# A change to a kernel

A Trainium2 kernel in raw Bass. Each change is traced through the code before it is run; then its result is given, and at the end why.

## The inputs

From the reference program:

~~~python
kernel_name = 'mk_early_fusion_embed_d1_tok_img768_r4_fc3607'
~~~

The reference program's inputs, by name, type and shape:

~~~text
x: float32 [64, 3, 96, 96]
x_txt: int32 [64, 32]
L0_tok_W: float32 [192, 768]
L0_tok_b: float32 [192]
L0_tok_class_token: float32 [1, 192]
L0_tok_pos_embedding: float32 [37, 192]
L0_txt_tune_ids: int32 [256]
L0_txt_base_weight: float32 [50257, 192]
L0_txt_train_weight: float32 [256, 192]
L0_attn_w_qkv: float32 [576, 192]
L0_attn_b_qkv: float32 [576]
L0_attn_w_proj: float32 [192, 192]
L0_attn_b_proj: float32 [192]
L0_ffn_ln1_g: float32 [192]
L0_ffn_ln1_b: float32 [192]
L0_ffn_qkv_w: float32 [576, 192]
L0_ffn_proj_w: float32 [192, 192]
L0_ffn_proj_b: float32 [192]
L0_ffn_ln2_g: float32 [192]
L0_ffn_ln2_b: float32 [192]
L0_ffn_gate_w: float32 [8, 192]
L0_ffn_gate_b: float32 [8]
L0_ffn_w1: float32 [8, 768, 192]
L0_ffn_b1: float32 [8, 768]
L0_ffn_w2: float32 [8, 192, 768]
L0_ffn_b2: float32 [8, 192]
~~~

## The kernel

This version passes the check below. Parts that the changes do not touch are left out, as marked.

~~~python
from contextlib import ExitStack
import concourse.bass as bass
from concourse import mybir
F32 = mybir.dt.float32
F32R = mybir.dt.float32r
BF16 = mybir.dt.bfloat16
I32 = mybir.dt.int32
U32 = mybir.dt.uint32
ALU = mybir.AluOpType
ACT = mybir.ActivationFunctionType
AX_X = mybir.AxisListType.X
P = 128
BATCH, IMG, TXT = 64, 36, 32
SEQ = 1 + IMG + TXT
TOKENS = BATCH * SEQ
TILES = 36
GROUPS = TILES // 4
ROWS = TILES * P
PAD = ROWS - TOKENS
C = 192
# ... lines 21 to 37 left out
QUEUED = 1 + C
def after(eng, sem, count):
    if not isinstance(count, int) or count > 0:
        eng.wait_ge(sem, count)
# ... lines 42 to 53 left out
    def sb(self, name, shape, dt=F32):
        return self.ctx.enter_context(self.nc.sbuf_tensor(self.phase + name, shape, dt))
    def psum(self, name, shape, dt=F32):
        return self.ctx.enter_context(self.nc.psum_tensor(self.phase + name, shape, dt))
    def sem(self, name):
        self.sems.append(self.nc.alloc_semaphore(self.phase + name))
        return self.sems[-1]
RING = 6
ROUNDS = IMG // 2 // RING
def embed(nc, d, rows_d):
    with ExitStack() as ctx:
        m = Memory(nc, ctx, "emb")
        w = m.sb("tok_w", [P, 6, C])
        patch = [m.sb(f"patch{k}", [P, 6, P]) for k in range(RING)]
        place = m.sb("place", [P, IMG // 2, C])
        bias = m.sb("tok_bias", [P, C])
        emb = [m.sb(f"emb{k}", [P, C]) for k in range(RING)]
        cls = m.sb("cls", [BATCH, 2, C])
        zero = m.sb("zero", [P, C])
        ids = m.sb("ids", [P, 16], I32)
        idf = m.sb("idf", [P, 16])
        tune = m.sb("tune", [P, TUNE], I32)
# ... lines 76 to 82 left out
        row = m.sb("row", [P, 16], I32)
        base = m.sb("base", [P, 16, C])
        train = m.sb("train", [P, 16, C])
        acc = [m.psum(f"emb_acc{k}", [P, 512]) for k in range(RING)]
        w_in, place_in, cls_in, ids_in = (m.sem(x) for x in ("w_in", "place_in", "cls_in", "ids_in"))
        patch_in = [m.sem(f"patch_in{k}") for k in range(RING)]
        place_done, cls_done, zero_done = m.sem("place_done"), m.sem("cls_done"), m.sem("zero_done")
        acc_done, emb_done = m.sem("acc_done"), m.sem("emb_done")
        stored = [m.sem(f"stored{k}") for k in range(RING)]
# ... lines 92 to 95 left out
        with nc.Block() as block:
            @block.sync
            def _(sp):
# ... lines 99 to 104 left out
                for half in range(2):
                    sp.dma_start(place[64 * half:64 * half + 64, :, :],
                                 d["pos"][1 + half:1 + half + 35:2, :].partition_broadcast(64)).then_inc(place_in, 16)
                sp.dma_start(bias[:, :], d["tok_b"].partition_broadcast(P)).then_inc(place_in, 16)
                for k in range(2, RING):
# ... lines 110 to 115 left out
                with sp.Fori(0, ROUNDS - 1) as i:
                    for k in range(RING):
                        sp.wait_ge(acc_done, RING * i + 1 + k)
                        load(RING * i + RING + k, k)
                        store(RING * i + k, k, RING * i + 1 + k)
                for t in range(RING * (ROUNDS - 1), RING * ROUNDS):
                    store(t, t % RING, t + 1)
                for k in range(RING):
# ... lines 124 to 155 left out
            def _(pe):
# ... lines 157 to 163 left out
                for k in range(RING):
                    tile(k, 1, 0)
                with pe.Fori(1, ROUNDS) as i:
                    for k in range(RING):
                        tile(k, i + 1, RING * (i - 1) + k + 1)
            @block.vector
            def _(dve):
# ... lines 171 to 187 left out
                dve.tensor_tensor(place[:, :, :], place[:, :, :],
# ... lines 189 to 192 left out
                def tile(t, k, n, stores):
                    dve.wait_ge(acc_done, n)
                    after(dve, stored[k], stores)
                    dve.tensor_tensor(emb[k][:, :], acc[k][:, 0:C],
                                      place[:, bass.ds(t, 1), :].rearrange("p a c -> p (a c)"),
                                      ALU.add).then_inc(emb_done, 1)
                for k in range(RING):
                    tile(k, k, 1 + k, 0)
                with dve.Fori(1, ROUNDS) as i:
                    for k in range(RING):
                        tile(RING * i + k, k, RING * i + 1 + k, 32 * i)
# ... lines 204 to 242 left out
def first_norm(nc, d, rows_d, h, x_all):
    with ExitStack() as ctx:
# ... lines 245 to 250 left out
        rows_in = [m.sem(f"rows_in{g}") for g in range(GROUPS)]
# ... lines 252 to 254 left out
        with nc.Block() as block:
            @block.sync
            def _(sp):
                sp.dma_start(ident[:, :], d["ident"]).then_inc(ident_in, 16)
                for g in range(GROUPS):
                    sp.dma_start(h[:, 4 * g:4 * g + 4, :],
                                 rows_d[512 * g:512 * g + 512, :].rearrange("(t p) c -> p t c", p=P)).then_inc(rows_in[g], 16)
                for g in range(GROUPS):
# ... lines 263 to 265 left out
            def _(dve):
# ... lines 267 to 274 left out
                def group(g):
                    stats(g)
                    apply(g - 1)
                    hold(dve, xn_done, 4 * g, n.turn)
                    norm_inverse(dve, n, g + 1)
                stats(0)
                norm_inverse(dve, n, 1)
                group(1)
                with dve.Fori(2, GROUPS) as g:
                    group(g)
                apply(GROUPS - 1)
            @block.scalar
            def _(act):
                def group(g):
                    norm_root(act, n, g + 1)
                    act.wait_ge(t_done, g + 1)
                    act.activation(x_all[:, 0, bass.ds(512 * g, 512)], ta[:, :], ACT.Copy).then_inc(ta_out, 1)
                    act.activation(x_all[0:CB, 1, bass.ds(512 * g, 512)], tb[0:CB, :], ACT.Copy).then_inc(tb_out, 1)
                group(0)
                with act.Fori(1, GROUPS) as g:
                    group(g)
            @block.tensor
            def _(pe):
                pe.wait_ge(ident_in, 16)
                def group(g):
                    after(pe, ta_out, g)
                    after(pe, tb_out, g)
                    for k in range(4):
                        pe.wait_ge(xn_done, 4 * g + k + 1)
                        pe.transpose(ta[:, P * k:P * k + P], xn[k][:, 0:P], ident[:, :])
                        mm = pe.transpose(tb[0:CB, P * k:P * k + P], xn[k][:, P:C], ident[:, :])
                    mm.then_inc(t_done, 1)
                group(0)
                with pe.Fori(1, GROUPS) as g:
                    group(g)
# ... lines 310 to 318 left out
def attention(nc, d, parts_d, x_all, ot_all, w_name, bias_name, rope):
    with ExitStack() as ctx:
# ... lines 321 to 379 left out
        with nc.Block() as block:
            @block.sync
            def _(sp):
# ... lines 383 to 431 left out
                run(sp.Fori, pair)
            @block.scalar
            def _(act):
# ... lines 435 to 512 left out
                run(act.Fori, pair)
            @block.gpsimd
            def _(pool):
# ... lines 516 to 538 left out
                with pool.Fori(1, CHUNKS // 2) as i:
# ... lines 540 to 542 left out
            def _(dve):
# ... lines 544 to 571 left out
                def negmax(g, place):
                    dve.wait_ge(s_done, g + 1)
                    half, b2 = place % 2, place // 2
# ... lines 575 to 623 left out
                run(dve.Fori, pair)
# ... lines 625 to 627 left out
            def _(pe):
# ... lines 629 to 710 left out
                run(pe.Fori, pair)
# ... lines 712 to 723 left out
def in_pairs(fori, group):
    group(1, 1)
    group(2, 0)
    with fori(2, GROUPS // 2) as i:
        group(2 * i - 1, 1)
        group(2 * i, 0)
    group(GROUPS - 2, 1)
    group(GROUPS - 1, 0)
def between(nc, d, h, ot_all, x_all, kept_d):
    with ExitStack() as ctx:
# ... lines 734 to 748 left out
        with nc.Block() as block:
            @block.sync
            def _(sp):
                sp.dma_start(wp[:, :, :], d["proj1_w"]).then_inc(w_in, 16)
                load_heads(sp, ots, ots_in, acc_done, ot_all, 0)
                sp.dma_start(ident[:, :], d["ident"]).then_inc(const_in, 16)
                for j, name in enumerate(("ln1_g", "ln1_b")):
                    sp.dma_start(gain[:, j:j + 1], d[name][0:P].rearrange("(p a) -> p a", a=1)).then_inc(const_in, 16)
                    sp.dma_start(gain[0:CB, 2 + j:3 + j], d[name][P:C].rearrange("(p a) -> p a", a=1)).then_inc(const_in, 16)
                def group(g, last=False):
                    if not last:
                        load_heads(sp, ots, ots_in, acc_done, ot_all, g + 1)
                    sp.wait_ge(hp_done, 4 * g + 4)
                    sp.dma_start(kept_d[bass.ds(512 * g, 512), :].rearrange("(t p) c -> p t c", p=P), hp[:, :, :]).then_inc(kept, 16)
                with sp.Fori(0, GROUPS - 1) as g:
                    group(g)
                group(GROUPS - 1, True)
                sp.wait_ge(kept, 16 * GROUPS)
            @block.vector
            def _(dve):
                hs = [hp[:, k, :] for k in range(4)]
                def rows_of(g):
                    return [tile_of(h, 4 * g + k) for k in range(4)]
                def add(g):
                    after(dve, kept, 16 * g)
                    after(dve, y_done, 4 * g)
                    for k in range(4):
                        dve.wait_ge(acc_done, 4 * g + k + 1)
                        dve.tensor_tensor(hs[k], acc[k][:, 0:C], rows_of(g)[k], ALU.add).then_inc(hp_done, 1)
                    norm_stats(dve, n1, hs, g + 1, hp_done)
                    norm_inverse(dve, n1, g + 1)
                def second(g):
                    after(dve, t_done, g)
                    norm_apply(dve, n2, [x[:, :] for x in xn], rows_of(g), g + 1, xn_done)
                def first(g):
                    norm_apply(dve, n1, rows_of(g), hs, g + 1, y_done)
                    after(dve, xn_done, 4 * g)
                    norm_stats(dve, n2, rows_of(g), g + 1, y_done)
                    norm_inverse(dve, n2, g + 1)
                def group(g):
                    add(g)
                    second(g - 1)
                    first(g)
                add(0)
                first(0)
                group(1)
                with dve.Fori(2, GROUPS) as g:
                    group(g)
                second(GROUPS - 1)
            @block.scalar
            def _(act):
                act.wait_ge(const_in, 16 * 5)
                def group(g):
                    norm_root(act, n2, g + 1)
                    if not (isinstance(g, int) and g == GROUPS - 1):
                        norm_root(act, n1, g + 2)
                    act.wait_ge(t_done, g + 1)
                    act.activation(x_all[:, 0, bass.ds(512 * g, 512)], ta[:, :], ACT.Identity, scale=gain[:, 0:1], bias=gain[:, 1:2]).then_inc(t_out, 1)
                    act.activation(x_all[0:CB, 1, bass.ds(512 * g, 512)], tb[0:CB, :], ACT.Identity, scale=gain[0:CB, 2:3], bias=gain[0:CB, 3:4]).then_inc(t_out, 1)
                norm_root(act, n1, 1)
                group(0)
                with act.Fori(1, GROUPS - 1) as g:
                    group(g)
                group(GROUPS - 1)
            @block.tensor
            def _(pe):
                pe.wait_ge(w_in, 16)
                def transposes(g):
                    after(pe, t_out, 2 * g)
                    for k in range(4):
                        pe.wait_ge(xn_done, 4 * g + k + 1)
                        pe.transpose(ta[:, P * k:P * k + P], xn[k][:, 0:P], ident[:, :])
                        mm = pe.transpose(tb[0:CB, P * k:P * k + P], xn[k][:, P:C], ident[:, :])
                    mm.then_inc(t_done, 1)
                def group(g):
                    project_heads(pe, ots, ots_in, acc, acc_done, wp, g + 1, hp_done)
                    transposes(g - 1)
                for g in range(2):
                    project_heads(pe, ots, ots_in, acc, acc_done, wp, g, hp_done)
                pe.wait_ge(const_in, 16 * 5)
                group(1)
                with pe.Fori(2, GROUPS - 1) as g:
# ... lines 831 to 836 stand in the diff
        ident = m.sb("ident", [P, P])
        wp = m.sb("wp", [P, 3, C])
        gain = m.sb("gain", [P, 4])
        gate_a = m.sb("gate_a", [P, EXPERTS])
        gate_c = m.sb("gate_c", [CB, EXPERTS])
        gate_b = m.sb("gate_b", [P, EXPERTS])
        trif = m.sb("trif", [P, P])
        tri = m.sb("tri", [P, P], BF16)
        ones = m.sb("ones", [P, P], BF16)
        eight = m.sb("eight", [P, EXPERTS])
        region = m.sb("region", [P, EXPERTS])
        valid = m.sb("valid", [P, TILES])
        dump = m.sb("dump", [P, TILES, 2])
        ots = [m.sb(f"ots{k}", [P, 3, P]) for k in range(4)]
        xp = m.sb("xp", [P, 4, C])
# ... lines 852 to 859 stand in the diff
        lg = m.sb("lg", [P, 4, EXPERTS])
        v8 = m.sb("v8", [P, 4, EXPERTS])
        i8 = m.sb("i8", [P, 4, EXPERTS], U32)
        idf = m.sb("idf", [P, 4, 2])
        mb = m.sb("mb", [P, 4, EXPERTS], BF16)
        seen_f = m.sb("seen_f", [P, EXPERTS])
        seen = m.sb("seen", [P, EXPERTS], BF16)
# ... lines 867 to 873 stand in the diff
        tb = m.psum("tb", [P, 512])
        lg_ps = m.psum("lg_ps", [P, 512])
        rk_ps = m.psum("rk_ps", [P, 512])
        const_in = m.sem("const_in")
        w_in = m.sem("w_in")
        N_CONST = 14
        ots_in = [m.sem(f"ots_in{k}") for k in range(4)]
        (acc_done, z1_done, xp_done, hk_in, sum_done, z_done, t_done, z_out, lg_done, lg_out, top, pick, seen_done,
         rank_done, slot, prep) = (m.sem(x) for x in (
# ... lines 883 to 889 stand in the diff
            def _(sp):
                def const(dst, src):
                    sp.dma_start(dst, src).then_inc(const_in, 16)
                sp.dma_start(wp[:, :, :], d["proj2_w"]).then_inc(w_in, 16)
                load_heads(sp, ots, ots_in, acc_done, ot_all, 0)
                const(ident[:, :], d["ident"])
                const(result_row[:, :, :], d["result_row"])
                for j, name in enumerate(("ln2_g", "ln2_b")):
                    const(gain[:, j:j + 1], d[name][0:P].rearrange("(p a) -> p a", a=1))
                    const(gain[0:CB, 2 + j:3 + j], d[name][P:C].rearrange("(p a) -> p a", a=1))
                const(gate_a[:, :], d["gate_wT"][0:P, :])
                const(gate_c[:, :], d["gate_wT"][P:C, :])
                const(gate_b[:, :], d["gate_b"].partition_broadcast(P))
                const(trif[:, :], d["tri"])
                const(eight[:, :], d["eight"])
                const(region[:, :], d["region"])
                const(valid[:, :], d["valid"])
                const(dump[:, :, :], d["dump"])
                def group(g, last=False):
                    if not last:
                        load_heads(sp, ots, ots_in, acc_done, ot_all, g + 1)
                    after(sp, sum_done, g)
                    sp.dma_start(hk[:, :, :], kept_d[bass.ds(512 * g, 512), :].rearrange("(t p) c -> p t c", p=P)).then_inc(hk_in, 16)
                group(0)
                with sp.Fori(1, GROUPS - 1) as g:
                    group(g)
                group(GROUPS - 1, True)
            @block.gpsimd
            def _(pool):
                pool.memset(ones[:, :], 1.0).then_inc(prep, 1)
                def send(g, k):
                    pool.wait_ge(z1_done, 3 * g + 3)
                    hold(pool, slot, 4 * g + 4, pool_turn)
                    for j in range(8):
                        z = (z0, z1)[j % 2][k]
# ... lines 925 to 933 stand in the diff
                dve.memset(seen[:, :], 0.0).then_inc(prep, 1)
                xs = [xp[:, k, :] for k in range(4)]
                def rows_and_stats(g):
                    rows = [tile_of(h, 4 * g + k) for k in range(4)]
                    after(dve, z_done, 4 * g)
                    after(dve, sum_done, g)
                    for k in range(4):
                        dve.wait_ge(acc_done, 4 * g + k + 1)
                        dve.tensor_tensor(xs[k], acc[k][:, 0:C], rows[k], ALU.add).then_inc(xp_done, 1)
# ... lines 943 to 949 stand in the diff
                    dve.wait_ge(hk_in, 16 * (g + 1))
                    dve.tensor_tensor(h[:, bass.ds(4 * g, 4), :], hk[:, :, :], xp[:, :, :], ALU.add).then_inc(sum_done, 1)
                def choose(g):
                    dve.wait_ge(lg_done, g + 1)
                    dve.tensor_tensor(lg[:, :, :], lg_ps[:, 0:32].rearrange("p (k e) -> p k e", e=EXPERTS),
                                      gate_b[:, :].unsqueeze(1).to_broadcast([P, 4, EXPERTS]), ALU.add).then_inc(lg_out, 1)
                    hold(dve, lg_out, g + 1, n.turn)
                    for k in range(4):
                        dve.max(v8[:, k, :], lg[:, k, :]).then_inc(top, 1)
                    hold(dve, top, 8 * g + 4, n.turn)
                    for k in range(4):
                        dve.max_index(i8[:, k, :], v8[:, k, :], lg[:, k, :]).then_inc(top, 1)
                    dve.tensor_copy(top2[:, bass.ds(4 * g, 4), :], v8[:, :, 0:2]).then_inc(pick, 1)
                    dve.wait_ge(top, 8 * g + 8)
                    dve.tensor_copy(idf[:, :, :], i8[:, :, 0:2]).then_inc(pick, 1)
                    dve.wait_ge(pick, 5 * g + 2)
                    for j in range(2):
                        dve.tensor_tensor(picked[:, :, j, :], eight[:, :].unsqueeze(1).to_broadcast([P, 4, EXPERTS]),
                                          idf[:, :, j:j + 1].to_broadcast([P, 4, EXPERTS]), ALU.is_equal).then_inc(pick, 1)
                    dve.wait_ge(pick, 5 * g + 4)
                    v = valid[:, bass.ds(4 * g, 4)]
                    dve.tensor_tensor(picked[:, :, :, :].rearrange("p t j e -> p t (j e)"), picked[:, :, :, :].rearrange("p t j e -> p t (j e)"),
                                      v.unsqueeze(2).to_broadcast([P, 4, 16]), ALU.mult).then_inc(pick, 1)
                    dve.wait_ge(pick, 5 * g + 5)
                    after(dve, rank_done, g)
                    dve.tensor_tensor(mb[:, :, :], picked[:, :, 0, :], picked[:, :, 1, :], ALU.add).then_inc(seen_done, 1)
                def place(g, k):
                    dve.wait_ge(seen_done, 2 * g + 1)
                    dve.tensor_reduce(group_sum[:, :], mb[:, :, :].rearrange("p k e -> p e k"), AX_X, ALU.add).then_inc(slot, 1)
                    dve.wait_ge(rank_done, g + 1)
                    dve.tensor_tensor(rank[:, :, :], rk_ps[:, 0:32].rearrange("p (k e) -> p k e", e=EXPERTS),
                                      region[:, :].unsqueeze(1).to_broadcast([P, 4, EXPERTS]), ALU.add).then_inc(slot, 1)
                    dve.wait_ge(slot, 4 * g + 2)
                    dve.tensor_tensor(seen_f[:, :], seen_f[:, :], group_sum[:, :], ALU.add).then_inc(lg_out_2, 1)
                    for j in range(2):
                        dve.tensor_tensor(prod[:, :, j, :], picked[:, :, j, :], rank[:, :, :], ALU.mult).then_inc(prod_done, 1)
# ... lines 986 to 992 stand in the diff
                                      dump[:, bass.ds(4 * g, 4), :], ALU.add).then_inc(slot, 1)
                lg_out_2, prod_done = m.sem("seen_sum"), m.sem("prod_done")
                rows_and_stats(0)
                normalized(0, 0)
                dve.wait_ge(const_in, 16 * N_CONST)
                dve.tensor_copy(tri[:, :], trif[:, :]).then_inc(prep, 1)
# ... lines 999 to 1007 stand in the diff
                dve.tensor_copy(counts[:, :], rk_ps[:, 64:64 + EXPERTS]).then_inc(prep, 1)
                dve.wait_ge(prep, 5)
            @block.scalar
            def _(act):
                def group(g, k):
# ... lines 1013 to 1019 stand in the diff
                    after(act, lg_done, g)
                    act.activation(za[:, :], ta[:, :], ACT.Identity, scale=gain[:, 0:1], bias=gain[:, 1:2]).then_inc(z_out, 1)
                    act.activation(zb[:, :], tb[0:CB, :], ACT.Identity, scale=gain[0:CB, 2:3], bias=gain[0:CB, 3:4]).then_inc(z_out, 1)
# ... lines 1023 to 1029 stand in the diff
                def transposes(g, b2):
                    after(pe, z_out, 2 * g)
                    for k in range(4):
                        pe.wait_ge(z_done, 4 * g + k + 1)
                        pe.transpose(ta[:, P * k:P * k + P], z0[b2][:, k, 1:1 + P], ident[:, :])
                        mm = pe.transpose(tb[0:CB, P * k:P * k + P], z0[b2][:, k, 1 + P:QUEUED], ident[:, :])
                    mm.then_inc(t_done, 1)
                def logits(g):
                    pe.wait_ge(z_out, 2 * g + 2)
                    after(pe, lg_out, g)
                    for k in range(4):
                        o = lg_ps[:, EXPERTS * k:EXPERTS * k + EXPERTS]
                        pe.matmul(o, za[:, P * k:P * k + P], gate_a[:, :], start=True, stop=False)
                        mm = pe.matmul(o, zb[:, P * k:P * k + P], gate_c[:, :], start=False, stop=True)
                    mm.then_inc(lg_done, 1)
                def count(g):
                    pe.wait_ge(seen_done, 2 * g + 1)
                    after(pe, slot, 4 * g)
                    for k in range(4):
                        o = rk_ps[:, EXPERTS * k:EXPERTS * k + EXPERTS]
                        pe.matmul(o, tri[:, :], mb[:, k, :], start=True, stop=False)
                        for j in range(k):
                            pe.matmul(o, ones[:, :], mb[:, j, :], start=False, stop=False)
                        mm = pe.matmul(o, ones[:, :], seen[:, :], start=False, stop=True)
                    mm.then_inc(rank_done, 1)
                project_heads(pe, ots, ots_in, acc, acc_done, wp, 0, xp_done)
                project_heads(pe, ots, ots_in, acc, acc_done, wp, 1, xp_done)
                pe.wait_ge(const_in, 16 * N_CONST)
                pe.wait_ge(prep, 4)
                def group(g, k):
# ... lines 1060 to 1072 stand in the diff
                pe.wait_ge(seen_done, 2 * GROUPS)
                pe.wait_ge(slot, 4 * GROUPS)
                pe.matmul(rk_ps[:, 64:64 + EXPERTS], ones[:, :], seen[:, :], start=True, stop=True).then_inc(rank_done, 1)
def plan(nc, d, queue_d, keep, shares, table):
    top2, counts = keep
    with ExitStack() as ctx:
        m = Memory(nc, ctx, "plan")
        eight = m.sb("eight", [P, EXPERTS])
        region = m.sb("region", [P, EXPERTS])
        number = m.sb("number", [P, TUNE])
        cf = m.sb("cf", [P, EXPERTS])
        ci = m.sb("ci", [P, EXPERTS], I32)
        ct = m.sb("ct", [P, EXPERTS], I32)
        tiles = m.sb("tiles", [P, EXPERTS])
        end = [m.sb(f"end{k}", [P, EXPERTS]) for k in range(2)]
        begin = m.sb("begin", [P, EXPERTS])
        fill = m.sb("fill", [P, EXPERTS], I32)
        tn = m.sb("tn", [P, MOE_TILES])
        cmp = m.sb("cmp", [P, MOE_TILES, EXPERTS])
        te = m.sb("te", [P, MOE_TILES])
        hot = m.sb("hot", [P, MOE_TILES, EXPERTS])
        first = m.sb("first", [P, MOE_TILES])
        real = m.sb("real", [P, MOE_TILES])
        local = m.sb("local", [P, MOE_TILES])
        base = m.sb("base", [P, MOE_TILES])
        diff = m.sb("diff", [P, TILES])
        ex = m.sb("ex", [P, TILES])
        den = m.sb("den", [P, TILES])
        filler = m.sb("filler", [P, 4, C])
        filler_row = m.sb("filler_row", [P, EXPERTS + 2, 4])
        surplus_row = m.sb("surplus_row", [P, MOE_TILES])
        const_in, rows_in, step, ex_done, diff_done = (
            m.sem(x) for x in ("const_in", "rows_in", "step", "ex_done", "diff_done"))
        filled = [m.sem(f"filled{k}") for k in range(2)]
        table_done = m.sem("table_done")
        def fill_rows(eng, start, e):
            rows = queue_d[bass.ds(start, SLOTS), :].rearrange("(t p) c -> p t c", p=P)
            eng.dma_start(rows[:, :, 1:QUEUED], filler[:, :, :]).then_inc(filled[e % 2], 16)
            eng.dma_start(rows[:, :, 0:1], filler_row[:, e, :].unsqueeze(2), allow_slow_non_contiguous=True).then_inc(filled[e % 2], 16)
        def fill_queues(eng, k):
            eng.wait_ge(rows_in, 32)
            eng.wait_ge(table_done, 1)
            fill_rows(eng, SURPLUS + SLOTS * k, EXPERTS + k)
            eng.wait_ge(table_done, 2)
            for e in range(k, EXPERTS, 2):
                start = eng.value_load(fill[0:1, e:e + 1], min_val=e * REGION, max_val=e * REGION + TOKENS)
                fill_rows(eng, start, e)
            eng.wait_ge(filled[k], 16 * (EXPERTS + 2))
        with nc.Block() as block:
            @block.sync
            def _(sp):
                sp.dma_start(eight[:, :], d["eight"]).then_inc(const_in, 16)
                sp.dma_start(region[:, :], d["region"]).then_inc(const_in, 16)
                sp.dma_start(number[:, :], d["number"]).then_inc(const_in, 16)
                sp.dma_start(filler_row[:, :, :], d["filler_row"]).then_inc(rows_in, 16)
                sp.dma_start(surplus_row[:, :], d["surplus_row"]).then_inc(rows_in, 16)
                fill_queues(sp, 0)
            @block.scalar
            def _(act):
                act.wait_ge(diff_done, 1)
                act.activation(ex[:, :], diff[:, :], ACT.Exp).then_inc(ex_done, 1)
                fill_queues(act, 1)
            @block.vector
            def _(dve):
                said = [0]
                def then(ins):
                    said[0] += 1
                    ins.then_inc(step, 1)
                    dve.wait_ge(step, said[0])
                dve.tensor_tensor(diff[:, :], top2[:, :, 1], top2[:, :, 0], ALU.subtract).then_inc(diff_done, 1)
                dve.memset(filler[:, :, :], 0.0).then_inc(table_done, 1)
                dve.wait_ge(const_in, 48)
                then(dve.tensor_scalar(ci[:, :], counts[:, :], float(SLOTS - 1), None, ALU.add))
                then(dve.tensor_scalar(ct[:, :], ci[:, :], SLOTS.bit_length() - 1, None, ALU.logical_shift_right))
                then(dve.tensor_copy(tiles[:, :], ct[:, :]))
                dve.tensor_tensor(fill[:, :], counts[:, :], region[:, :], ALU.add).then_inc(table_done, 1)
                src = tiles
                for k, by in enumerate((1, 2, 4)):
                    dst = end[k % 2]
                    then(dve.tensor_copy(dst[:, :], src[:, :]))
# ... lines 1153 to 1179 left out
def experts(nc, d, queue_d, y_d, table):
    with ExitStack() as ctx:
# ... lines 1182 to 1184 left out
        xr = [m.sb(f"xr{k}", [P, 4, QUEUED + CB]) for k in range(2)]
        place = [m.sb(f"place{k}", [P, 4], I32) for k in range(2)]
# ... lines 1187 to 1208 left out
        def run(fori, tile):
            for k in range(2):
                tile(0, k, True)
            with fori(1, MOE_TILES // 2) as i:
# ... lines 1213 to 1215 left out
        with nc.Block() as block:
            @block.sync
            def _(sp):
                sp.dma_start(ident[:, :], d["ident"]).then_inc(const_in, 16)
                def load(i, k, used):
# ... lines 1221 to 1226 left out
                    sp.dma_start(xr[k][:, :, 0:QUEUED], rows).then_inc(x_in[k], 16)
                    sp.dma_start(xr[k][:, :, QUEUED:], rows[:, :, 1 + P:QUEUED]).then_inc(x_in[k], 16)
# ... lines 1229 to 1244 left out
                with sp.Fori(1, MOE_TILES // 2) as i:
# ... lines 1246 to 1249 left out
            def _(pool):
                def tile(i, k, more):
# ... lines 1252 to 1254 left out
                    pool.tensor_copy(place[k][:, :], xr[k][:, :, 0]).then_inc(place_done, 1)
                    pool.wait_ge(place_done, t + 1)
                    for j in range(4):
                        hold(pool, y_done, 4 * t + j + 1, pool_turn)
                        pool.indirect_dma_start(y_d, bass.IndirectOffsetOnAxis(place[k][:, j:j + 1], 0),
                                                y[k][:, j, :], None).then_inc(stored[k], 16)
                run(pool.Fori, tile)
# ... lines 1262 to 1264 left out
            def _(act):
# ... lines 1266 to 1288 left out
                run(act.Fori, tile)
            @block.vector
            def _(dve):
# ... lines 1292 to 1319 left out
                run(dve.Fori, tile)
            @block.tensor
            def _(pe):
                pe.wait_ge(const_in, 16 * 7)
                def transposes(i, k):
                    t = 2 * i + k
                    pe.wait_ge(x_in[k], 32 * (i + 1))
                    after(pe, xf_done, 2 * t)
                    for j in range(4):
                        pe.transpose(ta[:, P * j:P * j + P], xr[k][:, j, 1:1 + P], ident[:, :])
                        mm = pe.transpose(tc[:, P * j:P * j + P], xr[k][:, j, 1 + P:], ident[:, :])
                    mm.then_inc(t_done, 1)
# ... lines 1332 to 1354 left out
                run(pe.Fori, tile)
def combine(nc, h, out_d, y_d, shares):
    with ExitStack() as ctx:
# ... lines 1358 to 1360 left out
        got_in = [m.sem(f"got_in{g}") for g in range(GROUPS)]
# ... lines 1362 to 1370 left out
        with nc.Block() as block:
            @block.sync
            def _(sp):
                for g in range(GROUPS):
# ... lines 1375 to 1377 left out
                for g in range(GROUPS):
# ... lines 1379 to 1381 left out
                sp.wait_ge(stored, 16 * (GROUPS + 1))
            @block.vector
            def _(dve):
                for g in range(GROUPS):
                    dve.wait_ge(got_in[g], 32 if g + 1 < GROUPS else 64)
# ... lines 1387 to 1396 left out
def vit_moe_layer(nc, d, out):
    rows_d = nc.dram_tensor("rows_scratch", [ROWS, C], F32, kind="Internal").ap()
    kept_d = nc.dram_tensor("kept_scratch", [ROWS, C], F32, kind="Internal").ap()
    queue_d = nc.dram_tensor("queue_scratch", [SURPLUS + 2 * SLOTS, QUEUED], F32, kind="Internal").ap()
# ... lines 1401 to 1404 left out
    with ExitStack() as ctx:
# ... lines 1406 to 1420 left out
        table = m.sb("table", [P, 2, MOE_TILES], I32)
# ... lines 1422 to 1487 left out
~~~

## The check

Each version is built for the chip and then run in the instruction-level simulator with its race detector on. The run must end, and the outputs must be finite and agree with the reference within bounds. A version can fail by a data race, a semaphore race, a deadlock, NaN or inf, wrong values, a read of memory that it has not written, or a refusal by the build. The simulator fills memory that was never written with NaN and refuses most reads of bytes that still belong to an earlier tile.

## Change 1, to the kernel above

~~~diff
--- before.py
+++ after.py
@@ -831,6 +831,15 @@
                     group(g)
                 for g in range(GROUPS - 2, GROUPS):
                     transposes(g)
+RING = 4
+def in_rings(fori, group):
+    for g in range(1, RING):
+        group(g, g)
+    with fori(1, GROUPS // RING) as i:
+        for k in range(RING):
+            group(RING * i + k, k)
+    for g in range(GROUPS // RING * RING, GROUPS):
+        group(g, g % RING)
 def dispatch(nc, d, h, ot_all, kept_d, queue_d, keep):
     with ExitStack() as ctx:
         m = Memory(nc, ctx, "disp")
@@ -852,8 +861,8 @@
         hk = m.sb("hk", [P, 4, C])
         picked = m.sb("picked", [P, 4, 2, EXPERTS])
         sl = m.sb("sl", [P, 4, 2])
-        z0 = [m.sb(f"z0_{k}", [P, 4, QUEUED]) for k in range(2)]
-        z1 = [m.sb(f"z1_{k}", [P, 4, QUEUED]) for k in range(2)]
+        z0 = [m.sb(f"z0_{k}", [P, 4, QUEUED]) for k in range(RING)]
+        z1 = [m.sb(f"z1_{k}", [P, 4, QUEUED]) for k in range(RING)]
         result_row = m.sb("result_row", [P, TILES, 2])
         za = m.sb("za", [P, 512])
         zb = m.sb("zb", [CB, 512])
@@ -867,7 +876,7 @@
         group_sum = m.sb("group_sum", [P, EXPERTS])
         rank = m.sb("rank", [P, 4, EXPERTS])
         prod = m.sb("prod", [P, 4, 2, EXPERTS])
-        slot_i = [m.sb(f"slot_i{k}", [P, 8], I32) for k in range(2)]
+        slot_i = [m.sb(f"slot_i{k}", [P, 8], I32) for k in range(RING)]
         n = NormGroup(m, "n3")
         acc = [m.psum(f"acc{k}", [P, 512]) for k in range(4)]
         ta = m.psum("ta", [P, 512])
@@ -883,7 +892,7 @@
              "acc_done", "z1_done", "xp_done", "hk_in", "sum_done", "z_done", "t_done", "z_out", "lg_done", "lg_out",
              "top", "pick", "seen_done", "rank_done", "slot", "prep"))
         pool_turn = m.sem("pool_turn")
-        sent = [m.sem(f"sent{k}") for k in range(2)]
+        sent = [m.sem(f"sent{k}") for k in range(RING)]
         top2, counts = keep
         with nc.Block() as block:
             @block.sync
@@ -925,9 +934,9 @@
                         pool.indirect_dma_start(queue_d, bass.IndirectOffsetOnAxis(slot_i[k][:, j:j + 1], 0),
                                                 z[:, j // 2, :], None).then_inc(sent[k], 16)
                 send(0, 0)
-                in_pairs(pool.Fori, send)
-                pool.wait_ge(sent[0], 128 * (GROUPS // 2 + 1))
-                pool.wait_ge(sent[1], 128 * (GROUPS // 2))
+                in_rings(pool.Fori, send)
+                for k in range(RING):
+                    pool.wait_ge(sent[k], 128 * len(range(k, GROUPS, RING)))
             @block.vector
             def _(dve):
                 dve.memset(seen_f[:, :], 0.0).then_inc(prep, 1)
@@ -943,7 +952,7 @@
                     norm_stats(dve, n, xs, g + 1, xp_done)
                     norm_inverse(dve, n, g + 1)
                 def normalized(g, k):
-                    after(dve, sent[k], 64 * (g - k))
+                    after(dve, sent[k], 128 // RING * (g - k))
                     after(dve, t_done, g - 1)
                     after(dve, z1_done, 3 * (g - 1))
                     norm_apply(dve, n, [z0[k][:, t, 1:QUEUED] for t in range(4)], xs, g + 1, z_done)
@@ -986,7 +995,7 @@
                     dve.wait_ge(prod_done, 2 * g + 2)
                     dve.wait_ge(lg_out_2, g + 1)
                     dve.tensor_copy(seen[:, :], seen_f[:, :]).then_inc(seen_done, 1)
-                    after(dve, sent[k], 64 * (g - k))
+                    after(dve, sent[k], 128 // RING * (g - k))
                     dve.tensor_reduce(sl[:, :, :], prod[:, :, :, :], AX_X, ALU.add).then_inc(slot, 1)
                     dve.wait_ge(slot, 4 * g + 3)
                     dve.tensor_tensor(slot_i[k][:, :].rearrange("p (k j) -> p k j", j=2), sl[:, :, :],
@@ -999,9 +1008,9 @@
                 def group(g, k):
                     rows_and_stats(g)
                     choose(g - 1)
-                    place(g - 1, 1 - k)
+                    place(g - 1, (k - 1) % RING)
                     normalized(g, k)
-                in_pairs(dve.Fori, group)
+                in_rings(dve.Fori, group)
                 choose(GROUPS - 1)
                 place(GROUPS - 1, 0)
                 dve.wait_ge(rank_done, GROUPS + 1)
@@ -1013,7 +1022,7 @@
                     norm_root(act, n, g + 1)
                     if isinstance(g, int) and g == 0:
                         act.wait_ge(const_in, 16 * N_CONST)
-                    after(act, sent[k], 64 * (g - k))
+                    after(act, sent[k], 128 // RING * (g - k))
                     for j, z in enumerate((z0, z1)):
                         act.activation(z[k][:, :, 0], result_row[:, bass.ds(4 * g, 4), j], ACT.Copy).then_inc(z1_done, 1)
                     act.wait_ge(t_done, g + 1)
@@ -1023,7 +1032,7 @@
                     act.wait_ge(z_done, 4 * g + 4)
                     act.activation(z1[k][:, :, 1:QUEUED], z0[k][:, :, 1:QUEUED], ACT.Copy).then_inc(z1_done, 1)
                 group(0, 0)
-                in_pairs(act.Fori, group)
+                in_rings(act.Fori, group)
             @block.tensor
             def _(pe):
                 pe.wait_ge(w_in, 16)
@@ -1060,13 +1069,13 @@
                     def project(*tiles):
                         if not (isinstance(g, int) and g == GROUPS - 1):
                             project_heads(pe, ots, ots_in, acc, acc_done, wp, g + 1, xp_done, tiles)
-                    transposes(g - 1, 1 - k)
+                    transposes(g - 1, (k - 1) % RING)
                     project(0)
                     logits(g - 1)
                     project(1)
                     count(g - 1)
                     project(2, 3)
-                in_pairs(pe.Fori, group)
+                in_rings(pe.Fori, group)
                 transposes(GROUPS - 1, 0)
                 logits(GROUPS - 1)
                 count(GROUPS - 1)
~~~

### Trace

1. Hunks in order.
- Hunk 1 adds module-level `RING = 4` and `in_rings` after `between`.
- Hunks 2 and 3 make `z0`, `z1` and `slot_i` four deep. Hunk 4 makes `sent` four deep.
- Hunk 5 has the pool queue run `in_rings(pool.Fori, send)` and then wait `128 * len(range(k, GROUPS, RING))` on each `sent[k]`.
- Hunk 6 (`normalized`), hunk 7 (`place`) and hunk 9 (scalar) change the wait to `128 // RING * (g - k)`.
- Hunk 8 (vector) and hunk 11 (tensor) replace `1 - k` by `(k - 1) % RING` and use `in_rings`. Hunk 10 does the same for the scalar loop.

2. Loop coverage. `TILES = 36`, so GROUPS = 9. `in_rings` runs g = 1, 2, 3 with k = g. `fori(1, 9 // 4 = 2)` makes one trip, i = 1: g = 4, 5, 6, 7 with k = 0..3. The tail is `range(8, 9)`: g = 8, k = 0. With the separate group 0, each group runs once. The last groups need an integer g so that `isinstance(g, int) and g == GROUPS - 1` skips the projection of group 9. g = 8 is a Python int, so it is skipped. Group 7 is inside the loop and projects group 8, which exists.

3. `sent` values. `send` makes 8 DMAs of 16, or 128 per group. Slot 0 serves g = 0, 4, 8; slots 1 to 3 serve two groups each. The wait before reuse is 32 * (g - k): at g = 0..3 it is 0; at g = 4, k = 0 it is 128; at g = 7, k = 3 it is 128; at g = 8, k = 0 it is 256. Each value is the full total of the earlier sends of that slot. Could the wait be met by a mixture with the next send's increments? `send(4, 0)` begins with `pool.wait_ge(z1_done, 15)`, which needs the scalar copies of group 4, and those follow its own wait on `sent[0]`. The slot has no newer DMA in flight. Final waits are 384, 256, 256, 256, equal to the totals.

4. Slot pairing across engines. At group(4, 0) vector calls `place(3, 3)`, tensor calls `transposes(3, 3)`, and group 3 was written with k = 3. At group(8, 0) both name slot 3 for group 7. The closing `place(GROUPS - 1, 0)` and `transposes(GROUPS - 1, 0)` name slot 0 for group 8, where 8 % 4 = 0. In `place(g, k)` the wait uses its own g and k: `place(4, 0)` waits 128. Index pairing holds.

5. Does tensor still read `z0[0]` when vector rewrites it for g = 4? `after(dve, t_done, g - 1)` waits for t_done 3, so groups 0 to 2 are transposed; group 0 is included. The scalar write of column 0 waits for `sent[k]`, and column 0 is outside `1:QUEUED`, which the transposes read. Reuse of `z1[k]` is covered by the same `sent[k]` wait.

6. Space. One `z` buffer is 4 * 193 * 4 = 3088 bytes per partition. Four more take 12352 bytes, and two `slot_i` 64 more. The attention and outer allocations are left out, so no total can be formed. Two more semaphores are added here.

7. The new name. Does `RING` already exist? Yes: `RING = 6` and `ROUNDS = IMG // 2 // RING` stand at module level before `embed`. `ROUNDS` was computed at import, when RING was 6: 36 // 2 // 6 = 3. `embed` reads the global `RING` when it is called, and the kernel is built after the whole module has been executed. So `embed` sees RING = 4 with ROUNDS = 3. No printed line of `embed` binds a local RING.

8. `embed` by hand with 4 and 3. There are 18 image tiles (`place` is `[P, IMG // 2, C]`), each holding 2 positions of 64 batches. Tensor runs `tile(k, 1, 0)` for k = 0..3, then i = 1, 2 with 4 each: 12 tiles. Vector does t = 0..3, then `tile(RING * i + k, ...)`: t = 4..11. Sync loads ahead `RING * i + RING + k`, up to 4 + 4 + 3 = 11, and stores 0..7 in its loop; then `range(4 * 2, 4 * 3)` stores t = 8..11. Tiles 12 to 17 are neither loaded, projected nor stored. Previously 6 * 3 = 18 covered all.

9. Does that hang? `acc_done` reaches 12; the printed waits are `RING * i + 1 + k`, at most n = 12 on vector. `stored[k]` waits are 32 * i, with the same ROUNDS on both sides. Printed counts stay consistent. The lines around the last `for k in range(RING)` and in the text part are left out; a wait there on a literal 18 tiles cannot be seen.

10. The consequence. `place` column t comes from positions 1 + half + 2t, so tiles 12..17 are image positions 25 to 36. Their rows, 12 per batch and 768 in all, go to no store in `rows_scratch`, which is `kind="Internal"`. `cls`, the text part and the `zero` padding serve other rows by their names; their stores lie in the omitted lines. Then `first_norm` loads all rows: `rows_d[512 * g:512 * g + 512, :]` into `h` for g = 0..8. Unwritten DRAM holds NaN in the simulator, so this load reads NaN rows. Nothing printed rewrites those rows first.

11. Other users of RING: the printed rest of the kernel shows only `embed`, `in_rings` and `dispatch`. PSUM in `embed` shrinks from six to four banks, which is harmless.

12. Weighing. The four-deep ring in `dispatch` traces clean. The certain fault is the rebound `RING`, which drops six of eighteen image tiles in `embed`, long before `dispatch`. It should show at the load of `rows_d` or the first arithmetic on it, as NaN from memory never written. The simulator may name this an uninitialised read, but DRAM scratch filled with NaN makes a non-finite report the likelier form. A hang from an unseen constant wait in `embed` is the smaller alternative.

Verdict before the run: it produces NaN or inf (chance of passing: 3 in 100).

### Result

The version produced NaN or inf.

~~~text
NonfiniteError: rows_scratch has 16896 nan elements, 17.1875%
~~~

## Trying a fix

Steps 7, 8 and 10 found this fault. The 17.1875% is of the 98304 elements that `first_norm` loads for g = 0; the 16896 NaN elements are 88 rows of 192: 12 positions in seven batches and 4 in the eighth. The new ring needs its own name, since left-out lines may read `RING`.

~~~diff
--- before.py
+++ after.py
@@ -832,6 +832,7 @@
                 for g in range(GROUPS - 2, GROUPS):
                     transposes(g)
-RING = 4
+SEND_RING = 4
 def in_rings(fori, group):
+    RING = SEND_RING
     for g in range(1, RING):
         group(g, g)
@@ -842,4 +843,5 @@
         group(g, g % RING)
 def dispatch(nc, d, h, ot_all, kept_d, queue_d, keep):
+    RING = SEND_RING
     with ExitStack() as ctx:
         m = Memory(nc, ctx, "disp")
~~~

The module-level `RING` stays 6, so `embed` again covers 6 * 3 = 18 tiles, while `in_rings` and the closures of `dispatch` read a local 4. The failing version already reached simulation, so the four-deep buffers likely fit. Remaining risk lies in `dispatch`, not known to have run at depth four: up to 32 scatters may be outstanding. Its `sent` totals 384, 256, 256, 256 and its slot indices agree, so a pass is likely. Chance of passing: 91 in 100.

The patched version passed the check.

The run confirms that keeping the global `RING` at 6 removes the failure and that `dispatch` passes with four slots; the patched version was not run on a chip. This cures the fault: `embed` builds 18 tiles again, no wait is added, and the four-deep buffers and `sent` semaphores all stay. Both hunks were tested together, so neither is proven alone. The local `RING = SEND_RING` shadows the global inside two functions, which works but leaves one name with two values.

## Why change 1 failed

The deciding rule is Python's late lookup of a global, seen in the code: a function body reads the value that stands when it is called, while `ROUNDS = IMG // 2 // RING` was computed once, at import. Before the change the printed module bound `RING` once, so the two always agreed. A chip would be harmed too: it would run the same 12 tiles and normalise whatever the scratch held for the missing rows (not run).

The trace in hindsight. The forecast of the trace was right. Step 7 decided it, with the second binding of `RING` against the already computed `ROUNDS`; step 8 holds as well, with 12 tiles of 18, and so do step 10's positions 25 to 36. Step 1 is loose, since hunk 10 holds no `1 - k` and merely replaces `in_pairs` by `in_rings`. The result settles the doubt in step 10 over the left-out stores of `embed`: the count of missing rows matches twelve positions per batch, so no hidden store covered them. It also settles the hang left open in steps 9 and 12, since the run got as far as reading `rows_scratch`. The choice in step 12 between NaN and an unwritten-read report was a guess, and the message confirms it. The clean tracing of `dispatch` in steps 2 to 5 agrees with the patched version, which keeps the four-deep ring; step 6 could form no space total, and that version built.

To carry over. When a change adds a module-level constant, search the whole file for the same name: functions defined earlier but called later take the new value, while constants already derived from the old one keep theirs.
